# Layer-0 epilogue moves work from the Vector to the Scalar engine, x1 spills are divided over two queues, and the layer-1 residual h is recomputed instead of stored

A Trainium2 kernel in raw Bass, reviewed for correctness before it was run.

## The reference

~~~python
import numpy as np
import jax
import jax.numpy as jnp
def _softmax(x, axis=-1):
    return jax.nn.softmax(x, axis=axis)
def _gelu(x):
    return jax.nn.gelu(x, approximate=True)
def _silu(x):
    return jax.nn.silu(x)
def _sigmoid(x):
    return jax.nn.sigmoid(x)
def _layernorm(x, axis=-1, eps=1e-05):
    m = jnp.mean(x, axis=axis, keepdims=True)
    v = jnp.var(x, axis=axis, keepdims=True)
    return (x - m) / jnp.sqrt(v + eps)
def _scatter_add(tgt, idx, src, axis=0):
    return tgt.at[idx].add(src)
def _segment_sum(src, seg, n):
    return jax.ops.segment_sum(src, seg, n)
kernel_name = 'mk_adj_preln_d2_adj_r2_9b021c'
def setup_inputs(seed: int=0):
    np.random.seed(seed)
    _w = jnp.asarray
    def _rec_inputs():
        import jax
        import jax.numpy as jnp
        _gk = jax.random.key(seed)
        x = -0.0005207 + 1.001 * jax.random.normal(jax.random.fold_in(_gk, 1), (8192, 128), jnp.float32)
        _a = jax.random.bernoulli(jax.random.fold_in(_gk, 2), 0.00195312, (8192, 8192))
        _a = jnp.logical_or(_a, jnp.swapaxes(_a, -1, -2))
        _a = jnp.logical_or(_a, jnp.eye(8192, dtype=bool))
        adj = _a.astype(jnp.int32)
        return (x, adj)
    x, adj = _rec_inputs()
    def _L0_gnn_setup():
        import jax, jax.numpy as jnp
        import numpy as np
        N = 4096
        F_IN = 128
        F_OUT = 128
        ALPHA = 0.2
        NEG_BIG = -9000000000000000.0
        key = jax.random.key(seed)
        k1, k2, k3, k4 = jax.random.split(key, 4)
        h = jax.random.normal(k1, (N, F_IN), dtype=jnp.float32)
        adj = jax.random.randint(k2, (N, N), 0, 2, dtype=jnp.int32)
        W = jax.random.normal(k3, (F_IN, F_OUT), dtype=jnp.float32) * (1.414 / np.sqrt(F_IN))
        a = jax.random.normal(k4, (2 * F_OUT, 1), dtype=jnp.float32) * (1.414 / np.sqrt(2 * F_OUT))
        return {'h': h, 'adj': adj, 'W': W, 'a': a}
    _L0_gnn_all = _L0_gnn_setup()
    _L0_gnn_in = {k: v for k, v in _L0_gnn_all.items() if k in ('W', 'a')}
    del _L0_gnn_all
    def _L1_gnn_setup():
        import jax, jax.numpy as jnp
        import numpy as np
        N, D, H = (4096, 128, 128)
        KEEP_RATIO = 0.5
        TEMP = 1.0
        COS_EPS = 0.0001
        NEG = -9000000000000000.0
        def _cos_normalize(x):
            n = jnp.linalg.norm(x, axis=-1, keepdims=True)
            return x / jnp.maximum(n, COS_EPS)
        key = jax.random.key(seed)
        k1, k2, k3, k4 = jax.random.split(key, 4)
        features = jax.random.normal(k1, (N, D), dtype=jnp.float32)
        adj = jax.random.randint(k2, (N, N), 0, 2, dtype=jnp.int32)
        Wq = jax.random.normal(k3, (H, D), dtype=jnp.float32) * 0.001
        Wk = jax.random.normal(k4, (H, D), dtype=jnp.float32) * 0.001
        return {'features': features, 'adj': adj, 'Wq': Wq, 'Wk': Wk}
    _L1_gnn_all = _L1_gnn_setup()
    _L1_gnn_in = {k: v for k, v in _L1_gnn_all.items() if k in ('Wq', 'Wk')}
    del _L1_gnn_all
    return {'x': x, 'adj': adj, 'L0_gnn_W': _L0_gnn_in['W'], 'L0_gnn_a': _L0_gnn_in['a'], 'L1_gnn_Wq': _L1_gnn_in['Wq'], 'L1_gnn_Wk': _L1_gnn_in['Wk']}
def reference(x, adj, L0_gnn_W, L0_gnn_a, L1_gnn_Wq, L1_gnn_Wk):
    import jax
    import jax.numpy as jnp
    def _L0_gnn_ref(h, adj, W, a):
        import jax, jax.numpy as jnp
        import numpy as np
        N = 4096
        F_IN = 128
        F_OUT = 128
        ALPHA = 0.2
        NEG_BIG = -9000000000000000.0
        wh = h @ W
        wh1 = wh @ a[:F_OUT, :]
        wh2 = wh @ a[F_OUT:, :]
        e = wh1 + wh2.T
        e = jnp.where(e > 0, e, ALPHA * e)
        e = jnp.where(adj > 0, e, NEG_BIG)
        attention = jax.nn.softmax(e, axis=-1)
        h_prime = attention @ wh
        return jax.nn.elu(h_prime)
    def _L1_gnn_ref(features, adj, Wq, Wk):
        import jax, jax.numpy as jnp
        import numpy as np
        N, D, H = (4096, 128, 128)
        KEEP_RATIO = 0.5
        TEMP = 1.0
        COS_EPS = 0.0001
        NEG = -9000000000000000.0
        def _cos_normalize(x):
            n = jnp.linalg.norm(x, axis=-1, keepdims=True)
            return x / jnp.maximum(n, COS_EPS)
        Qn = _cos_normalize(features @ Wq.T)
        Kn = _cos_normalize(features @ Wk.T)
        raw_att = Kn @ Qn.T
        att = jnp.where(adj > 0, raw_att, NEG) * TEMP
        att = jax.nn.softmax(att, axis=1)
        prop_fea = att @ features
        adj_mask = (jnp.sum(adj, axis=1) > 0).astype(features.dtype)[:, None]
        prop_fea = adj_mask * prop_fea + (1.0 - adj_mask) * features
        return (1.0 - KEEP_RATIO) * prop_fea + KEEP_RATIO * features
    h = jnp.maximum(_layernorm(x, axis=-1), 0.0)
    x = x + _L0_gnn_ref(h, adj, L0_gnn_W, L0_gnn_a)
    h = jnp.maximum(_layernorm(x, axis=-1), 0.0)
    x = x + _L1_gnn_ref(h, adj, L1_gnn_Wq, L1_gnn_Wk)
    return x
_drawn_inputs = setup_inputs
def setup_inputs(seed=0):
    import zlib
    import numpy as np
    out = dict(_drawn_inputs(seed))
    spreads = {}
    factors = {}
    for name, (base, spread) in spreads.items():
        noise = np.random.default_rng([zlib.crc32(name.encode()), seed]).standard_normal(out[name].shape)
        drawn = base * np.exp(spread * noise) if base else spread * noise
        out[name] = jnp.asarray(drawn.astype(out[name].dtype))
    for name, factor in factors.items():
        out[name] = (out[name] * factor).astype(out[name].dtype)
    return out
~~~

## The kernel before

This version passed the check below.

Parts that the change does not touch are left out, as marked.

~~~python
import numpy as np
import concourse.bass as bass
from concourse import mybir
from contextlib import ExitStack
F32, F16, I32 = mybir.dt.float32, mybir.dt.float16, mybir.dt.int32
ALU = mybir.AluOpType
ACT = mybir.ActivationFunctionType
AX = mybir.AxisListType
N, D, P = 8192, 128, 128
T = N // P
IW = 512
NI = N // IW
NJ = T // 2
STEP = 2048
RING = 4
RING0 = 8
LAG = 3
C0 = 1024
NC0 = N // C0
IT0 = C0 // P
U0 = T // (STEP // C0)
G0 = U0 // RING0
IT1 = IW // P
G1 = T // (STEP // IW) // RING
VW = D + 2
UW = 2 * D + 2
TG = T // 4
X_GROUPS = (0, 2, 4, 8, 12, TG)
LEAD = 7
EPS = 1e-5
ALPHA = 0.2
LIFT = 10.0
LIFT_V = 4.0
BELOW = 1.0 - 2.0 ** -11
EMPTY = 2.0 ** -110
COS_EPS = 1e-4
ZT = 4
ZR = 4
TINY = 1e-30
LIFT_H = 64.0
W_TOP = 4096.0
EARLY = 4
FOLDS = (0, 16, 48, T)
LN = ("diff", "total", "m2", "dsq", "between", "var", "rstd", "nbias")
EPI0 = ("den", "neg", "elu", "x1", "stats") + LN + ("hi", "lo")
EPI1 = ("some", "max", "recip", "scale", "keep", "kept", "lows", "y")
def graph_layers(nc, x, adj, w, wt, a, wqk, wkq, out):
    ctx = ExitStack()
    with ctx:
        def sb(name, shape, dt=F32):
            return ctx.enter_context(nc.sbuf_tensor(name, shape, dt))
        def sem(name):
            return ctx.enter_context(nc.semaphore(name))
        a_rows = nc.dram_tensor("a_rows", [T, P], F32, kind="Internal").ap()
        x1_dram = nc.dram_tensor("x1_dram", [P, N], F32, kind="Internal").ap()
        h_dram = nc.dram_tensor("h_dram", [P, N], F32, kind="Internal").ap()
        k_rows = nc.dram_tensor("k_rows", [T, P], F32, kind="Internal").ap()
        ident = sb("ident", [P, P])
        ident16 = sb("ident16", [P, P], F16)
        w_scale = sb("w_scale", [P, 6])
        m_sb = sb("m_sb", [P, P])
        a_sb = sb("a_sb", [P, 2])
        wqk_sb = sb("wqk_sb", [P, 2 * D])
        empty_w = sb("empty_w", [P, P])
        v_sum = sb("v_sum", [P, D + 1])
# ... lines 66 to 120 left out
        bank = ctx.enter_context(nc.psum_tensor("bank", [P, 8, 512], F32))
# ... lines 122 to 147 left out
        s_vh = sem("values_high")
        s_vl = sem("values_low")
        s_adj = [sem(f"adj_in{k}") for k in range(RING0)]
        s_sg = sem("mask_ready")
        s_p = sem("weights_ready")
        s_used = sem("weights_used")
        s_free = sem("layer0_sums_read")
        s_pre = sem("sums_preset")
        s_ev = sem("epilogue0_vector")
        s_ea = sem("epilogue0_scalar")
        s_x1w = sem("x1_written")
        s_hw = sem("h_written")
        s_wkq = sem("wkq_in")
        s_m0 = sem("query_key_product_ready")
        s_wsum = sem("weight_sizes_summed")
        s_wtop = sem("weight_tops_ready")
        s_wk = sem("weight_split_step")
        s_ht = sem("ht_ready")
        s_hc = [sem("even_ht_copied"), sem("odd_ht_copied")]
        s_qk = sem("qk_ready")
        s_sq = sem("squares_ready")
# ... lines 169 to 227 left out
        def _(sp):
            def load_x(i):
                q = slice(X_GROUPS[i] * IW, X_GROUPS[i + 1] * IW)
                sp.dma_start(xs[:, q], x[:, q]).then_inc(s_x[i], 16)
            load_x(0)
            load_x(1)
            sp.dma_start(w_ext[:, 0:D], w).then_inc(s_w, 16)
            sp.dma_start(wt_sb[:, :], wt).then_inc(s_w, 16)
            sp.dma_start(a_sb[:, :], a).then_inc(s_w, 16)
            sp.dma_start(wqk_sb[:, :], wqk).then_inc(s_w, 16)
            for i in range(2, len(X_GROUPS) - 1):
                load_x(i)
            sp.dma_start(wkq_sb, wkq).then_inc(s_wkq, 16)
            adj_lanes = adj.rearrange("b j p n -> p b j n")
            def load0(c, j, k):
                sp.dma_start(slot(k, I32).rearrange("p (b j n) -> p b j n", b=2, j=1),
                             adj_lanes[:, bass.ds(2 * c, 2), bass.ds(j, 1), :]).then_inc(s_adj[k], 16)
            def load1(i, j, k):
                sp.dma_start(adj_ring[:, k, :].rearrange("p (b j n) -> p b j n", b=1, j=2),
                             adj_lanes[:, bass.ds(i, 1), bass.ds(2 * j, 2), :]).then_inc(s_adj[k], 16)
            for k in range(RING0):
                load0(0, k, k)
            sp.wait_ge(s_word, 2)
            sp.dma_start(a_rows[:, :], row_word).then_inc(s_aw, 16)
            sp.wait_ge(s_aw, 16)
            a_flat = a_rows.rearrange("t p -> (t p)")
            def load_r(c, par):
                row = a_flat[bass.ds(c * C0, C0)].rearrange("(o n) -> o n", o=1)
                sp.dma_start(r_ring[:, par, :], row.to_broadcast([P, C0])).then_inc(s_rin[par], 16)
            load_r(0, 0)
            def chunk(c, par):
                first = isinstance(c, int) and c == 0
                last = isinstance(c, int) and c == NC0 - 1
                def group(g):
                    for k in range(RING0):
                        sp.wait_ge(s_used, U0 * c + RING0 * (g - 1) + k + 1)
                        load0(c, RING0 * g + k, k)
                if not first:
                    group(0)
                if not (first or last):
                    sp.wait_ge(s_p, U0 * c)
                    load_r(c + 1, 1 - par)
                with sp.Fori(0, G0 - 2) as h:
                    group(h + 1)
                if first:
                    load_r(1, 1)
                group(G0 - 1)
            chunks0(chunk)
            for k in range(RING):
                sp.wait_ge(s_used, NC0 * U0 - RING0 + k + 1)
                load1(0, k, k)
            sp.wait_ge(s_rr, 1)
            sp.dma_start(k_rows[0:FOLDS[1], :], k_row_sb).then_inc(s_rw, 16)
            sp.wait_ge(s_rw, 16)
            sp.wait_ge(s_p, NC0 * U0)
            sp.dma_start(e_t, k_rows.rearrange("t p -> (t p)")[0:IW].rearrange("(o n) -> o n", o=1)
                         .to_broadcast([P, IW])).then_inc(s_rk, 16)
            def chunk1(i, par):
                first = isinstance(i, int) and i == 0
                def group(g):
                    for k in range(RING):
                        sp.wait_ge(s_m, RING * (G1 * i + g - 1) + k + 1)
                        load1(i, RING * g + k, k)
                if not first:
                    group(0)
                if first:
                    group(1)
                    sp.wait_ge(s_rr, 2)
                    sp.dma_start(k_rows[FOLDS[1]:T, :], k_rows_sb[FOLDS[1]:T, :]).then_inc(s_rw, 16)
                    for g in range(2, G1):
                        group(g)
# ... lines 299 to 303 left out
        def _(pool):
# ... lines 305 to 308 left out
            nc.gpsimd.memset(empty_w[:, :], EMPTY).then_inc(s_const, 1)
            nc.gpsimd.memset(u_buf[:, :, D:D + 2], 1.0).then_inc(s_const, 1)
            for g in range(TG):
                pool.wait_ge(s_stat, len(LN) * (g // 4 + 1))
                if g >= 2:
                    pool.wait_ge(s_h1t, g - 1)
                t = 4 * g + 3
                nc.gpsimd.tensor_scalar(h_ring[:, g % 2, 3 * P:4 * P], xs[:, t * P:(t + 1) * P],
                                        rstd[:, t:t + 1], nbias[:, t:t + 1], ALU.mult, ALU.add).then_inc(s_h1p, 1)
            pool.wait_ge(s_ab, 5)
            nc.gpsimd.partition_all_reduce(ab_top[:, :], ab_max[:, :], P, bass.bass_isa.ReduceOp.max).then_inc(s_top, 1)
            nc.gpsimd.tensor_copy(ident16[:, :], ident[:, :]).then_inc(s_ident, 1)
            pool.wait_ge(s_wsum, 2)
            nc.gpsimd.partition_all_reduce(w_scale[:, 2:4], w_scale[:, 0:2], P,
                                           bass.bass_isa.ReduceOp.max).then_inc(s_wtop, 1)
            for g in range(NI):
                pool.wait_ge(s_sq, g + 1)
# ... lines 326 to 331 left out
        def _(act):
            act.wait_ge(s_wa, 1)
            nc.scalar.activation(w_ext[:, D:VW], bank[:, 7, 0:2], ACT.Copy).then_inc(s_wa_sb, 1)
            def copy_h1t(g, start=False):
                act.wait_ge(s_h1t, g + 1)
# ... lines 337 to 368 left out
            act.wait_ge(s_vsum, 1)
            nc.scalar.activation(v_sum[:, 0:D], bank[:, 6, 0:D], ACT.Copy).then_inc(s_vsum, 1)
            act.wait_ge(s_at, 1)
            act.wait_ge(s_ab, 13)
            nc.scalar.activation(at_sb, bank[0:T, 7, 0:P], ACT.Exp, bias=shift[0:T, 1:2]).then_inc(s_atc, 1)
            nc.scalar.activation(th_col[:, :], th_col[:, :], ACT.Exp, bias=shift[:, 1:2]).then_inc(s_exp0, 1)
            act.wait_ge(s_ab, 16)
            nc.scalar.activation(f_col[:, :], f_col[:, :], ACT.Exp, bias=shift[:, 4:5]).then_inc(s_exp0, 1)
            def value_high(q):
                act.wait_ge(s_vz, q + 1)
                nc.scalar.activation(v2_tiles[:, ZT * q:ZT * q + ZT, 0:D + 1], vz_ring[:, q % ZR, :, :],
                                     ACT.Copy).then_inc(s_vh, 1)
            def sizes():
                act.wait_ge(s_w, 64)
                nc.scalar.activation(w_tmp[:, 0:2 * D], wqk_sb[:, :], ACT.Abs, accum_out=w_scale[:, 0:1]).then_inc(s_wsum, 1)
                act.wait_ge(s_m0, 1)
                nc.scalar.activation(m_sb[:, :], bank[:, 7, 0:D], ACT.Copy).then_inc(s_wk, 1)
                nc.scalar.activation(w_tmp[:, 2 * D:3 * D], bank[:, 7, 0:D], ACT.Abs, accum_out=w_scale[:, 1:2]).then_inc(s_wsum, 1)
            def preset(par):
# ... lines 388 to 392 left out
            def epilogue(c, par):
                at = lambda step: len(EPI0) * c + EPI0.index(step) + 1
                def quotient():
                    act.wait_ge(s_ev, at("den"))
                    for it in range(IT0):
                        ins = nc.scalar.activation(z_buf[:, it * P:(it + 1) * P], acc0(par, it)[:, 0:D], ACT.Copy,
                                                   scale=den[:, 0, it:it + 1])
                    ins.then_inc(s_free, 1)
                    if not (isinstance(c, int) and c == NC0 - 1):
                        act.wait_ge(s_free, c + 1)
                        act.nop(nofuse=True)
                        preset(par)
                def exponential():
                    act.wait_ge(s_ev, at("neg"))
                    nc.scalar.activation(e_buf, e_buf, ACT.Exp).then_inc(s_ea, 1)
                def root():
                    act.wait_ge(s_ev, at("x1"))
                    act.dma_start(x1_dram[:, bass.ds(c * C0, C0)], xs[:, bass.ds(c * C0, C0)]).then_inc(s_x1w, 16)
                    act.wait_ge(s_ev, at("var"))
                    nc.scalar.activation(small[:, 4, 0:IT0], small[:, 3, 0:IT0], ACT.Sqrt,
                                         scale=1.0 / (LIFT_H * LIFT_H)).then_inc(s_ea, 1)
                def normalised(lo=0, hi=IT0):
                    if lo == 0:
                        act.wait_ge(s_ev, at("nbias"))
                        if not (isinstance(c, int) and c == 0):
                            act.wait_ge(s_hw, 16 * c)
                    act.nop(nofuse=True)
                    for it in range(lo, hi):
                        ins = nc.scalar.activation(h_buf[:, it * P:(it + 1) * P], xs[:, bass.ds(c * C0 + it * P, P)],
                                                   ACT.Relu, bias=nbias[:, it:it + 1], scale=rstd[:, it:it + 1])
                    if hi < IT0:
                        return
                    ins.then_inc(s_ea, 1)
                    act.wait_ge(s_ea, 3 * c + 3)
                    act.dma_start(h_dram[:, bass.ds(c * C0, C0)], h_buf).then_inc(s_hw, 16)
                return quotient, exponential, root, normalised
            def chunk(c, par):
                first = isinstance(c, int) and c == 0
                if first:
                    parts = {2 * (q - ZR) + 2: (lambda q=q: value_high(q)) for q in range(ZR, T // ZT)}
                    parts[25] = lambda: preset(1)
                    value_high(0)
                    value_high(1)
                    mask0(0, 1)
                    for q in range(2, ZR):
                        value_high(q)
                else:
                    parts = dict(zip((5, 9, 13, 17), epilogue(c - 1, 1 - par)))
                    if c == 1:
                        parts[24] = sizes
                for u in range(2 if first else 0, U0):
                    mask0(c, u)
                    if u in parts:
                        parts[u]()
            chunks0(chunk)
            act.wait_ge(s_x1w, 16 * (NC0 - 1))
            def copy_ht(g):
                act.wait_ge(s_ht, g + 1)
                nc.scalar.activation(both(g), ht_bank(g).rearrange("p (s n) -> p s n", s=2), ACT.Copy).then_inc(s_hc[0], 1)
            def square(g):
                act.wait_ge(s_qk, g + 1)
                if g >= 2:
                    act.wait_ge(s_hs, g - 1)
                nc.scalar.activation(sq_ring[:, g % 2, :], qk_banks(g), ACT.Square).then_inc(s_sq, 1)
            def roots(b):
                act.wait_ge(s_red, FOLDS[b + 1] // 4)
                cols = norms[:, :, FOLDS[b]:FOLDS[b + 1]]
                nc.scalar.activation(cols, cols, ACT.Sqrt).then_inc(s_nr, 1)
            def key_high(i):
                act.wait_ge(s_ks, i + 1)
                nc.scalar.activation(k_buf[:, 0, i * IW:(i + 1) * IW], e_t, ACT.Copy).then_inc(s_hi, 1)
            def load_factors(i):
                act.wait_ge(s_lo, i)
                act.wait_ge(s_rw, 16 if i * IT1 < FOLDS[1] else 32)
                row = k_rows.rearrange("t p -> (t p)")[i * IW:(i + 1) * IW].rearrange("(o n) -> o n", o=1)
                act.dma_start(e_t, row.to_broadcast([P, IW])).then_inc(s_rk, 16)
# ... lines 469 to 487 left out
            copy_ht(10)
            square(8)
            normalised(0, IT0 // 2)
            square(9)
            normalised(IT0 // 2, IT0)
            key_high(0)
            square(10)
            square(11)
            roots(1)
            act.wait_ge(s_x1w, 16 * NC0)
            copy_ht(12)
            copy_ht(14)
            for g in range(12, NI):
                square(g)
            roots(2)
            nc.scalar.activation(warm[:, :], ident[:, 0:1], ACT.Exp)
            act.wait_ge(s_hw, 16 * NC0)
            def exps(n, k, halves=(0, 1)):
                for hf in halves:
                    act.wait_ge(s_s, 2 * n + hf + 1)
                    for m in range(2):
                        j = 4 * (n % (T // 4)) + 2 * hf + m
                        ins = nc.scalar.activation(p_ring[:, k, (2 * hf + m) * IW:(2 * hf + m + 1) * IW],
                                                   bank[:, 2 * hf + m, :], ACT.Exp, scale=q_scale[:, j:j + 1])
                    ins.then_inc(s_e, 1)
            def high_part(n, k):
                act.wait_ge(s_m, n + 1)
                nc.scalar.activation(hl_buf[:, 0, k, :], p_ring[:, k, :], ACT.Copy).then_inc(s_ph, 1)
            def epilogue1(i, par):
                at = lambda step: len(EPI1) * i + EPI1.index(step) + 1
                def quotient():
                    act.wait_ge(s_fv, at("scale"))
                    act.wait_ge(s_lo, min(i + 3, NI))
                    for it in range(IT1):
                        ins = nc.scalar.activation(e_t[:, it * P:(it + 1) * P], acc1(par, it)[:, 0:D], ACT.Copy,
                                                   scale=den[:, 3, it:it + 1])
                    ins.then_inc(s_ofree, 1)
                def store():
                    act.wait_ge(s_fv, at("y"))
                    act.dma_start(out[:, bass.ds(i * IW, IW)], e_y).then_inc(s_out, 16)
                return quotient, store
            def residual(i):
                act.dma_start(e_x1, x1_dram[:, bass.ds(i * IW, IW)]).then_inc(s_fin, 16)
                act.dma_start(e_h, h_dram[:, bass.ds(i * IW, IW)]).then_inc(s_fin, 16)
            def chunk1(i, par):
                first = isinstance(i, int) and i == 0
                parts = {}
                if not first:
                    quotient, store = epilogue1(i - 1, 1 - par)
                    parts = {(0, 2): lambda: key_high(i + 1), (1, 1): quotient, (2, 1): store, (2, 2): lambda: residual(i),
                             (2, 3): lambda: load_factors(i + 2)}
                    if i + 1 >= NI:
                        parts.pop((0, 2))
                    if i + 2 >= NI:
                        parts.pop((2, 3))
                else:
                    parts = {(0, 0): lambda: load_factors(1), (1, 2): lambda: key_high(1), (2, 1): lambda: load_factors(2)}
                for g in range(G1):
                    for k in range(RING):
                        n = RING * (G1 * i + g) + k
                        exps(n, k)
                        if not (first and g == k == 0):
                            high_part(n - 1, (k - 1) % RING)
                        if (g, k) in parts:
                            parts[g, k]()
            act.wait_ge(s_nf, 3 * len(FOLDS) - 4)
            residual(0)
            chunks1(chunk1)
# ... lines 556 to 560 left out
        def _(dve):
            V = nc.vector
            def variance(stats, lo, hi, at, done):
                me, mo = stats[:, lo:hi, 1], stats[:, lo:hi, 4]
                qe, qo = stats[:, lo:hi, 2], stats[:, lo:hi, 5]
                diff, total, sq, var = (small[:, i, lo:hi] for i in range(4))
                V.tensor_tensor(diff, me, mo, ALU.subtract).then_inc(done, 1)
                V.tensor_tensor(total, me, mo, ALU.add).then_inc(done, 1)
                V.tensor_tensor(sq, qe, qo, ALU.add).then_inc(done, 1)
                dve.wait_ge(done, at("m2"))
                V.tensor_tensor(var, diff, diff, ALU.mult).then_inc(done, 1)
                dve.wait_ge(done, at("dsq"))
                V.tensor_scalar(var, var, 0.25, EPS, ALU.mult, ALU.add).then_inc(done, 1)
                dve.wait_ge(done, at("between"))
                V.scalar_tensor_tensor(var, sq, 1.0 / D, var, ALU.mult, ALU.add).then_inc(done, 1)
            def scale_bias(lo, hi, at, done):
                V.reciprocal(rstd[:, lo:hi], small[:, 4, lo:hi]).then_inc(done, 1)
                dve.wait_ge(done, at("rstd"))
                V.scalar_tensor_tensor(nbias[:, lo:hi], small[:, 1, lo:hi], -0.5, rstd[:, lo:hi],
                                       ALU.mult, ALU.mult).then_inc(done, 1)
            def norm1(g):
                if g >= 2:
                    dve.wait_ge(s_h1t, g - 1)
                for k in range(3):
                    t = 4 * g + k
                    ins = V.tensor_scalar(h_ring[:, g % 2, k * P:(k + 1) * P], xs[:, t * P:(t + 1) * P],
                                          rstd[:, t:t + 1], nbias[:, t:t + 1], ALU.mult, ALU.add)
                ins.then_inc(s_h1, 1)
            ln_at = lambda q: (lambda step: len(LN) * q + LN.index(step) + 1)
            def statistics(g):
                if g >= TG:
                    return
                if g in X_GROUPS:
                    dve.wait_ge(s_x[X_GROUPS.index(g)], 16)
                for t in range(4 * g, 4 * g + 4):
                    ins = V.bn_stats(stats1[:, t, :], xs[:, t * P:(t + 1) * P])
# ... lines 597 to 606 left out
            quarter_scales(0)
            dve.wait_ge(s_stat, len(LN))
            norm1(0)
            norm1(1)
            for g in range(4, LEAD):
                statistics(g)
            for g in range(TG - 2):
                q = g // 4 + 1
                if g % 4 == 2 and q < 4:
                    dve.wait_ge(s_stat, len(LN) * (q + 1))
                norm1(g + 2)
                if g % 4 == 1 and q < 4:
# ... lines 619 to 622 left out
            dve.wait_ge(s_whc, T // 4)
            V.tensor_scalar(ab_col[:, 0, :], v0[:, :, D], 1.0 - ALPHA, None, ALU.mult).then_inc(s_ab, 1)
            V.tensor_scalar(ab_col[:, 1, :], v0[:, :, D + 1], ALPHA - 1.0, None, ALU.mult).then_inc(s_ab, 1)
            V.reduce_max(ab_max[:, 2:3], v0[:, :, D + 1], AX.X).then_inc(s_ab, 1)
            dve.wait_ge(s_ab, 2)
# ... lines 628 to 633 left out
            top_a, top_nb, top_b = (ab_top[:, i:i + 1] for i in range(3))
            V.tensor_scalar(ab_col[:, 0, :], ab_col[:, 0, :], top_nb, None, ALU.min).then_inc(s_ab, 1)
            V.tensor_tensor(shift[:, 0:1], top_a, top_nb, ALU.min).then_inc(s_ab, 1)
            V.tensor_scalar(th_col[:, :], ab_col[:, 1, :], top_a, None, ALU.min).then_inc(s_ab, 1)
            V.tensor_scalar(f_col[:, :], ab_col[:, 1, :], top_a, 0.0, ALU.subtract, ALU.max).then_inc(s_ab, 1)
            V.scalar_tensor_tensor(shift[:, 2:3], top_b, ALPHA - 1.0, top_a, ALU.mult, ALU.subtract).then_inc(s_ab, 1)
# ... lines 640 to 646 left out
            V.tensor_scalar(shift[:, 4:5], shift[:, 3:4], -1.0, LIFT_V, ALU.mult, ALU.add).then_inc(s_ab, 1)
            def split_words(word, x, done, first):
                halves = word.bitcast(F16).rearrange("p (n s) -> p n s", s=2)
                V.tensor_scalar(halves[:, :, 1], x, BELOW, None, ALU.mult).then_inc(done, 1)
                dve.wait_ge(done, first)
                V.tensor_tensor(halves[:, :, 0], x, halves[:, :, 1], ALU.subtract).then_inc(done, 1)
            dve.wait_ge(s_atc, 1)
            split_words(row_word, at_sb, s_word, 1)
# ... lines 655 to 668 left out
                                ALU.subtract).then_inc(s_vl, 1)
            def epilogue(c, par):
                at = lambda step: len(EPI0) * c + EPI0.index(step) + 1
                def denominators():
                    dve.wait_ge(s_used, U0 * (c + 1))
                    for b in range(3):
                        g = acc0_group(par, b)
                        ins = V.reciprocal(den[:, 0, 3 * b:3 * b + g.shape[1]], g[:, :, D])
                    ins.then_inc(s_ev, 1)
                def negative():
                    dve.wait_ge(s_free, c + 1)
                    V.tensor_scalar(e_buf, z_buf, 0.0, None, ALU.min).then_inc(s_ev, 1)
                def residual():
                    dve.wait_ge(s_ea, 3 * c + 1)
                    V.scalar_tensor_tensor(z_buf, z_buf, 0.0, e_buf, ALU.max, ALU.add).then_inc(s_ev, 1)
                    dve.wait_ge(s_ev, at("elu"))
                    x1 = xs[:, bass.ds(c * C0, C0)]
                    V.scalar_tensor_tensor(x1, z_buf, -1.0, x1, ALU.add, ALU.add).then_inc(s_ev, 1)
                def moments():
                    dve.wait_ge(s_ev, at("x1"))
                    dve.nop(nofuse=True)
                    for it in range(IT0):
                        ins = V.bn_stats(stats2[:, it, :], xs[:, bass.ds(c * C0 + it * P, P)])
                    ins.then_inc(s_ev, 1)
                    dve.wait_ge(s_ev, at("stats"))
                    variance(stats2, 0, IT0, at, s_ev)
                def scales():
                    dve.wait_ge(s_ea, 3 * c + 2)
                    scale_bias(0, IT0, at, s_ev)
                def split():
                    dve.wait_ge(s_ea, 3 * c + 3)
                    h8 = h_buf.rearrange("p (t f) -> p t f", f=D)
                    hi = u_buf[:, bass.ds(c * IT0, IT0), 0:D]
                    V.tensor_copy(hi, h8).then_inc(s_ev, 1)
                    dve.wait_ge(s_ev, at("hi"))
                    V.tensor_tensor(u_buf[:, bass.ds(c * IT0, IT0), D + 2:UW], h8, hi, ALU.subtract).then_inc(s_ev, 1)
                return denominators, negative, residual, moments, scales, split
            def split_weights():
                dve.wait_ge(s_wtop, 1)
                tops, scales = w_scale[:, 2:4], w_scale[:, 4:6]
                V.tensor_scalar(tops, tops, TINY, 1.0 / W_TOP, ALU.max, ALU.mult).then_inc(s_wk, 1)
                dve.wait_ge(s_wk, 2)
                V.reciprocal(scales, tops).then_inc(s_wk, 1)
                dve.wait_ge(s_wk, 3)
                for src, tmp, col in ((wqk_sb, 0, 4), (m_sb, 2 * D, 5)):
                    n = src.shape[1]
# ... lines 715 to 717 left out
                for src, tmp, col in ((wqk_sb, 0, 4), (m_sb, 2 * D, 5)):
                    n = src.shape[1]
                    V.scalar_tensor_tensor(w_tmp16[:, 2 * tmp + n:2 * tmp + 2 * n], src[:, :], w_scale[:, col:col + 1],
                                           w_tmp16[:, 2 * tmp:2 * tmp + n], ALU.mult, ALU.subtract).then_inc(s_wk, 1)
                V.tensor_scalar(w_scale[:, 0:1], w_scale[:, 4:5], LIFT_H * COS_EPS, None, ALU.mult).then_inc(s_wk, 1)
                V.tensor_tensor(w_scale[:, 1:2], w_scale[:, 4:5], w_scale[:, 4:5], ALU.mult).then_inc(s_wk, 1)
                dve.wait_ge(s_wk, 9)
# ... lines 725 to 727 left out
            def chunk(c, par):
                first = isinstance(c, int) and c == 0
                if first:
                    parts = {2 * (q - ZR) + 1: (lambda q=q: value_scaled(q)) for q in range(ZR, T // ZT)}
                    parts |= {2 * (q - ZR) + 2: (lambda q=q: value_low(q)) for q in range(ZR, T // ZT)}
                    value_scaled(0)
                    for q in range(1, ZR):
                        value_scaled(q)
                        value_low(q - 1)
                    value_low(ZR - 1)
                else:
                    parts = dict(zip((3, 7, 10, 11, 15, 19), epilogue(c - 1, 1 - par)))
                    if c == 1:
                        parts[27] = split_weights
                dve.wait_ge(s_rin[par], 8 * c + 16 - 8 * par)
                dve.nop(nofuse=True)
                for u in range(U0):
                    k = u % RING0
                    n = U0 * c + u
                    dve.wait_ge(s_sg, n + 1)
                    dve.nop(nofuse=True)
                    for jj in range(2):
                        half = words0(k)[:, :, jj, :]
                        ins = V.scalar_tensor_tensor(half, r_ring[:, par, :].rearrange("p (b n) -> p b n", b=2),
                                                     th_word[:, 2 * u + jj:2 * u + jj + 1], half, ALU.max, ALU.mult)
                    ins.then_inc(s_p, 1)
                    if u in parts:
                        parts[u]()
            chunks0(chunk)
            dve.wait_ge(s_x1w, 16 * (NC0 - 1))
            def copy_ht(g):
                dve.wait_ge(s_ht, g + 1)
                V.tensor_copy(both(g), ht_bank(g).rearrange("p (s n) -> p s n", s=2)).then_inc(s_hc[1], 1)
            def norm_sums(g):
                dve.wait_ge(s_hs, g + 1)
                V.reduce_sum(norms[:, :, 4 * g:4 * g + 4].rearrange("p s t -> p t s"),
                             half_ring[:, g % 2, :].rearrange("p (t s f) -> p t s f", t=4, s=2), AX.X).then_inc(s_red, 1)
            def factors(b):
                dve.wait_ge(s_nr, b + 1)
                cols = slice(FOLDS[b], FOLDS[b + 1])
                V.tensor_scalar(norms[:, :, cols], norms[:, :, cols], w_scale[:, 0:1], None, ALU.max).then_inc(s_nf, 1)
                dve.wait_ge(s_nf, 3 * b + 1)
                V.reciprocal(k_scale[:, cols], norms[:, 1, cols])
                V.reciprocal(q_scale[:, cols], norms[:, 0, cols]).then_inc(s_nf, 1)
                dve.wait_ge(s_nf, 3 * b + 2)
                V.tensor_scalar(k_scale[:, cols], k_scale[:, cols], w_scale[:, 1:2], None, ALU.mult).then_inc(s_nf, 1)
            def copy_rows(b):
                dve.wait_ge(s_tr, b + 1)
# ... lines 776 to 778 left out
                    V.tensor_copy(k_rows_sb, bank[0:T, 7, 0:P]).then_inc(s_rr, 1)
            def key_scaled(i):
                dve.wait_ge(s_kt, i + 1)
                dve.wait_ge(s_rk, 16 * (i + 1))
                V.tensor_tensor(e_t, key_bank(i), e_t, ALU.mult).then_inc(s_ks, 1)
            def key_low(i):
                dve.wait_ge(s_hi, i + 1)
                V.tensor_tensor(k_buf[:, 1, i * IW:(i + 1) * IW], e_t, k_buf[:, 0, i * IW:(i + 1) * IW],
                                ALU.subtract).then_inc(s_lo, 1)
            denominators, negative, residual, moments, scales, split = epilogue(NC0 - 1, 1)
            copy_ht(1)
            norm_sums(0)
            norm_sums(1)
            copy_ht(3)
            norm_sums(2)
            norm_sums(3)
            copy_ht(5)
            factors(0)
            denominators()
            copy_rows(0)
            negative()
            copy_ht(7)
            residual()
            norm_sums(4)
            norm_sums(5)
            moments()
            copy_ht(9)
            norm_sums(6)
            scales()
            norm_sums(7)
            copy_ht(11)
            key_scaled(0)
            norm_sums(8)
            split()
            key_low(0)
            for g in range(9, 12):
                norm_sums(g)
            factors(1)
            dve.wait_ge(s_x1w, 16 * NC0)
            copy_ht(13)
            copy_ht(15)
            for g in range(12, NI):
                norm_sums(g)
            factors(2)
            def mask(n, k, turn):
                dve.wait_ge(s_e, 2 * n + 2)
                dve.wait_ge(s_adj[k], 16 * (SN0 + turn + 1))
                V.scalar_tensor_tensor(p_ring[:, k, :], adj_ring[:, k, :], 0.0, p_ring[:, k, :],
# ... lines 827 to 831 left out
            def epilogue1(i, par):
# ... lines 833 to 836 left out
                def factors():
                    dve.wait_ge(s_pv, RING * G1 * (i + 1))
                    V.tensor_scalar(c22(1), s, 0.0, 0.5 / LIFT_H, ALU.is_gt, ALU.mult).then_inc(s_fv, 1)
                    V.tensor_scalar(c22(0), s, TINY, None, ALU.max).then_inc(s_fv, 1)
                    dve.wait_ge(s_fv, at("max"))
                    V.reciprocal(c4(2), c4(0)).then_inc(s_fv, 1)
                    dve.wait_ge(s_fv, at("recip"))
                    V.tensor_tensor(c4(3), c4(2), c4(1), ALU.mult).then_inc(s_fv, 1)
                    V.tensor_scalar(c4(0), c4(1), -1.0, 1.0 / LIFT_H, ALU.mult, ALU.add).then_inc(s_fv, 1)
                def kept():
                    dve.wait_ge(s_fv, at("keep"))
                    dve.wait_ge(s_fin, 32 * (i + 1))
                    if i == 0:
                        dve.wait_ge(s_rw, 32)
                    else:
                        dve.wait_ge(s_out, 16 * i)
                    for it in range(IT1):
                        f = slice(it * P, (it + 1) * P)
                        ins = V.scalar_tensor_tensor(e_y[:, f], e_h[:, f], den[:, 0, it:it + 1], e_x1[:, f],
                                                     ALU.mult, ALU.add)
                    ins.then_inc(s_fv, 1)
                def total():
                    dve.wait_ge(s_fv, at("kept"))
                    dve.wait_ge(s_ofree, i + 1)
                    for it in range(0, IT1, 2):
# ... lines 862 to 864 left out
                    ins.then_inc(s_fv, 1)
                    dve.wait_ge(s_fv, at("lows"))
                    V.tensor_tensor(e_y, e_y, e_t, ALU.add).then_inc(s_fv, 1)
                return factors, kept, total
# ... lines 869 to 894 left out
        def _(pe):
# ... lines 896 to 898 left out
            pe.wait_ge(s_ident, 2)
            def transpose(dst, src, done):
                for k in range(4):
                    f = slice(k * P, (k + 1) * P)
                    ins = nc.tensor.transpose(dst[:, f], src[:, f], ident[:, :])
                ins.then_inc(done, 1)
            def t1(g, r, start=False):
                pe.wait_ge(s_h1, g + 1)
# ... lines 907 to 1088 left out
def kernel(x, adj, L0_gnn_W, L0_gnn_a, L1_gnn_Wq, L1_gnn_Wk):
# ... lines 1090 to 1104 left out
    args = [nc.dram_tensor(n, v.shape, mybir.dt.from_np(v.dtype), kind="ExternalInput").ap() for n, v in arrays.items()]
    args.append(nc.dram_tensor("out", (P, N), F32, kind="ExternalOutput").ap())
# ... lines 1107 to 1111 left out
~~~

## The change

The change relieves the Vector engine and DRAM traffic around the layer-0 epilogue. The Scalar engine now forms the negative part for ELU as Relu(-z) followed by Exp(-·), and it writes the high fp16 half of h. The scaled h no longer goes to DRAM: the layer-norm scale and bias of all 64 tiles are kept, and layer 1 rebuilds h from the reloaded x1. Spills of x1 are divided between the Scalar queue (chunks 0, 4, 7) and the SP queue (the other five), with one semaphore per pair of chunks that a group of transposed copies overwrites.

~~~diff
--- before.py
+++ after.py
@@ -39,11 +39,13 @@
 TINY = 1e-30
 LIFT_H = 64.0
 W_TOP = 4096.0
 EARLY = 4
+X1_EARLY = (0, 4, 7)
+X1_LATE = (1, 5, 2, 6, 3)
 FOLDS = (0, 16, 48, T)
 LN = ("diff", "total", "m2", "dsq", "between", "var", "rstd", "nbias")
-EPI0 = ("den", "neg", "elu", "x1", "stats") + LN + ("hi", "lo")
+EPI0 = ("den", "elu", "x1", "stats") + LN + ("lo",)
 EPI1 = ("some", "max", "recip", "scale", "keep", "kept", "lows", "y")
 def graph_layers(nc, x, adj, w, wt, a, wqk, wkq, out):
     ctx = ExitStack()
     with ctx:
@@ -52,9 +54,8 @@
         def sem(name):
             return ctx.enter_context(nc.semaphore(name))
         a_rows = nc.dram_tensor("a_rows", [T, P], F32, kind="Internal").ap()
         x1_dram = nc.dram_tensor("x1_dram", [P, N], F32, kind="Internal").ap()
-        h_dram = nc.dram_tensor("h_dram", [P, N], F32, kind="Internal").ap()
         k_rows = nc.dram_tensor("k_rows", [T, P], F32, kind="Internal").ap()
         ident = sb("ident", [P, P])
         ident16 = sb("ident16", [P, P], F16)
         w_scale = sb("w_scale", [P, 6])
@@ -153,11 +154,13 @@
         s_used = sem("weights_used")
         s_free = sem("layer0_sums_read")
         s_pre = sem("sums_preset")
         s_ev = sem("epilogue0_vector")
+        s_neg = sem("negative_part_ready")
+        s_uh = sem("h_high_ready")
         s_ea = sem("epilogue0_scalar")
-        s_x1w = sem("x1_written")
-        s_hw = sem("h_written")
+        s_x1w = [sem(f"x1_written{p}") for p in range(NC0 // 2)]
+        s_eh = sem("residual_h_ready")
         s_wkq = sem("wkq_in")
         s_m0 = sem("query_key_product_ready")
         s_wsum = sem("weight_sizes_summed")
         s_wtop = sem("weight_tops_ready")
@@ -272,8 +275,11 @@
                 if first:
                     load_r(1, 1)
                 group(G0 - 1)
             chunks0(chunk)
+            for c in X1_LATE:
+                sp.wait_ge(s_ev, len(EPI0) * c + EPI0.index("x1") + 1)
+                sp.dma_start(x1_dram[:, c * C0:(c + 1) * C0], xs[:, c * C0:(c + 1) * C0]).then_inc(s_x1w[c % (NC0 // 2)], 16)
             for k in range(RING):
                 sp.wait_ge(s_used, NC0 * U0 - RING0 + k + 1)
                 load1(0, k, k)
             sp.wait_ge(s_rr, 1)
@@ -402,30 +408,34 @@
                         act.wait_ge(s_free, c + 1)
                         act.nop(nofuse=True)
                         preset(par)
                 def exponential():
-                    act.wait_ge(s_ev, at("neg"))
-                    nc.scalar.activation(e_buf, e_buf, ACT.Exp).then_inc(s_ea, 1)
+                    act.wait_ge(s_free, c + 1)
+                    nc.scalar.activation(e_buf, z_buf, ACT.Relu, scale=-1.0).then_inc(s_neg, 1)
+                    act.wait_ge(s_neg, c + 1)
+                    nc.scalar.activation(e_buf, e_buf, ACT.Exp, scale=-1.0).then_inc(s_ea, 1)
                 def root():
-                    act.wait_ge(s_ev, at("x1"))
-                    act.dma_start(x1_dram[:, bass.ds(c * C0, C0)], xs[:, bass.ds(c * C0, C0)]).then_inc(s_x1w, 16)
+                    if c in X1_EARLY:
+                        act.wait_ge(s_ev, at("x1"))
+                        act.dma_start(x1_dram[:, bass.ds(c * C0, C0)], xs[:, bass.ds(c * C0, C0)]).then_inc(
+                            s_x1w[c % (NC0 // 2)], 16)
                     act.wait_ge(s_ev, at("var"))
                     nc.scalar.activation(small[:, 4, 0:IT0], small[:, 3, 0:IT0], ACT.Sqrt,
                                          scale=1.0 / (LIFT_H * LIFT_H)).then_inc(s_ea, 1)
                 def normalised(lo=0, hi=IT0):
                     if lo == 0:
                         act.wait_ge(s_ev, at("nbias"))
-                        if not (isinstance(c, int) and c == 0):
-                            act.wait_ge(s_hw, 16 * c)
                     act.nop(nofuse=True)
                     for it in range(lo, hi):
                         ins = nc.scalar.activation(h_buf[:, it * P:(it + 1) * P], xs[:, bass.ds(c * C0 + it * P, P)],
-                                                   ACT.Relu, bias=nbias[:, it:it + 1], scale=rstd[:, it:it + 1])
+                                                   ACT.Relu, bias=nbias[:, c * IT0 + it:c * IT0 + it + 1],
+                                                   scale=rstd[:, c * IT0 + it:c * IT0 + it + 1])
                     if hi < IT0:
                         return
                     ins.then_inc(s_ea, 1)
                     act.wait_ge(s_ea, 3 * c + 3)
-                    act.dma_start(h_dram[:, bass.ds(c * C0, C0)], h_buf).then_inc(s_hw, 16)
+                    nc.scalar.activation(u_buf[:, bass.ds(c * IT0, IT0), 0:D], h_buf.rearrange("p (t f) -> p t f", f=D),
+                                         ACT.Copy).then_inc(s_uh, 1)
                 return quotient, exponential, root, normalised
             def chunk(c, par):
                 first = isinstance(c, int) and c == 0
                 if first:
@@ -444,10 +454,10 @@
                     mask0(c, u)
                     if u in parts:
                         parts[u]()
             chunks0(chunk)
-            act.wait_ge(s_x1w, 16 * (NC0 - 1))
             def copy_ht(g):
+                act.wait_ge(s_x1w[g // 4], 32)
                 act.wait_ge(s_ht, g + 1)
                 nc.scalar.activation(both(g), ht_bank(g).rearrange("p (s n) -> p s n", s=2), ACT.Copy).then_inc(s_hc[0], 1)
             def square(g):
                 act.wait_ge(s_qk, g + 1)
@@ -493,16 +503,14 @@
             key_high(0)
             square(10)
             square(11)
             roots(1)
-            act.wait_ge(s_x1w, 16 * NC0)
             copy_ht(12)
             copy_ht(14)
             for g in range(12, NI):
                 square(g)
             roots(2)
             nc.scalar.activation(warm[:, :], ident[:, 0:1], ACT.Exp)
-            act.wait_ge(s_hw, 16 * NC0)
             def exps(n, k, halves=(0, 1)):
                 for hf in halves:
                     act.wait_ge(s_s, 2 * n + hf + 1)
                     for m in range(2):
@@ -527,22 +535,28 @@
                     act.dma_start(out[:, bass.ds(i * IW, IW)], e_y).then_inc(s_out, 16)
                 return quotient, store
             def residual(i):
                 act.dma_start(e_x1, x1_dram[:, bass.ds(i * IW, IW)]).then_inc(s_fin, 16)
-                act.dma_start(e_h, h_dram[:, bass.ds(i * IW, IW)]).then_inc(s_fin, 16)
+            def residual_h(i):
+                act.wait_ge(s_fin, 16 * (i + 1))
+                for it in range(IT1):
+                    f, t = slice(it * P, (it + 1) * P), i * IT1 + it
+                    ins = nc.scalar.activation(e_h[:, f], e_x1[:, f], ACT.Relu, bias=nbias[:, t:t + 1], scale=rstd[:, t:t + 1])
+                ins.then_inc(s_eh, 1)
             def chunk1(i, par):
                 first = isinstance(i, int) and i == 0
                 parts = {}
                 if not first:
                     quotient, store = epilogue1(i - 1, 1 - par)
-                    parts = {(0, 2): lambda: key_high(i + 1), (1, 1): quotient, (2, 1): store, (2, 2): lambda: residual(i),
+                    parts = {(0, 2): lambda: key_high(i + 1), (1, 1): quotient, (2, 1): store, (2, 2): lambda: residual(i), (3, 2): lambda: residual_h(i),
                              (2, 3): lambda: load_factors(i + 2)}
                     if i + 1 >= NI:
                         parts.pop((0, 2))
                     if i + 2 >= NI:
                         parts.pop((2, 3))
                 else:
-                    parts = {(0, 0): lambda: load_factors(1), (1, 2): lambda: key_high(1), (2, 1): lambda: load_factors(2)}
+                    parts = {(0, 0): lambda: load_factors(1), (1, 2): lambda: key_high(1), (2, 1): lambda: load_factors(2),
+                             (2, 2): lambda: residual_h(0)}
                 for g in range(G1):
                     for k in range(RING):
                         n = RING * (G1 * i + g) + k
                         exps(n, k)
@@ -572,12 +586,13 @@
                 dve.wait_ge(done, at("dsq"))
                 V.tensor_scalar(var, var, 0.25, EPS, ALU.mult, ALU.add).then_inc(done, 1)
                 dve.wait_ge(done, at("between"))
                 V.scalar_tensor_tensor(var, sq, 1.0 / D, var, ALU.mult, ALU.add).then_inc(done, 1)
-            def scale_bias(lo, hi, at, done):
-                V.reciprocal(rstd[:, lo:hi], small[:, 4, lo:hi]).then_inc(done, 1)
+            def scale_bias(lo, hi, at, done, base=0):
+                to = slice(base + lo, base + hi)
+                V.reciprocal(rstd[:, to], small[:, 4, lo:hi]).then_inc(done, 1)
                 dve.wait_ge(done, at("rstd"))
-                V.scalar_tensor_tensor(nbias[:, lo:hi], small[:, 1, lo:hi], -0.5, rstd[:, lo:hi],
+                V.scalar_tensor_tensor(nbias[:, to], small[:, 1, lo:hi], -0.5, rstd[:, to],
                                        ALU.mult, ALU.mult).then_inc(done, 1)
             def norm1(g):
                 if g >= 2:
                     dve.wait_ge(s_h1t, g - 1)
@@ -674,11 +689,8 @@
                     for b in range(3):
                         g = acc0_group(par, b)
                         ins = V.reciprocal(den[:, 0, 3 * b:3 * b + g.shape[1]], g[:, :, D])
                     ins.then_inc(s_ev, 1)
-                def negative():
-                    dve.wait_ge(s_free, c + 1)
-                    V.tensor_scalar(e_buf, z_buf, 0.0, None, ALU.min).then_inc(s_ev, 1)
                 def residual():
                     dve.wait_ge(s_ea, 3 * c + 1)
                     V.scalar_tensor_tensor(z_buf, z_buf, 0.0, e_buf, ALU.max, ALU.add).then_inc(s_ev, 1)
                     dve.wait_ge(s_ev, at("elu"))
@@ -693,17 +705,16 @@
                     dve.wait_ge(s_ev, at("stats"))
                     variance(stats2, 0, IT0, at, s_ev)
                 def scales():
                     dve.wait_ge(s_ea, 3 * c + 2)
-                    scale_bias(0, IT0, at, s_ev)
+                    scale_bias(0, IT0, at, s_ev, c * IT0)
                 def split():
                     dve.wait_ge(s_ea, 3 * c + 3)
                     h8 = h_buf.rearrange("p (t f) -> p t f", f=D)
                     hi = u_buf[:, bass.ds(c * IT0, IT0), 0:D]
-                    V.tensor_copy(hi, h8).then_inc(s_ev, 1)
-                    dve.wait_ge(s_ev, at("hi"))
+                    dve.wait_ge(s_uh, c + 1)
                     V.tensor_tensor(u_buf[:, bass.ds(c * IT0, IT0), D + 2:UW], h8, hi, ALU.subtract).then_inc(s_ev, 1)
-                return denominators, negative, residual, moments, scales, split
+                return denominators, residual, moments, scales, split
             def split_weights():
                 dve.wait_ge(s_wtop, 1)
                 tops, scales = w_scale[:, 2:4], w_scale[:, 4:6]
                 V.tensor_scalar(tops, tops, TINY, 1.0 / W_TOP, ALU.max, ALU.mult).then_inc(s_wk, 1)
@@ -735,9 +746,9 @@
                         value_scaled(q)
                         value_low(q - 1)
                     value_low(ZR - 1)
                 else:
-                    parts = dict(zip((3, 7, 10, 11, 15, 19), epilogue(c - 1, 1 - par)))
+                    parts = dict(zip((3, 10, 11, 15, 19), epilogue(c - 1, 1 - par)))
                     if c == 1:
                         parts[27] = split_weights
                 dve.wait_ge(s_rin[par], 8 * c + 16 - 8 * par)
                 dve.nop(nofuse=True)
@@ -753,10 +764,10 @@
                     ins.then_inc(s_p, 1)
                     if u in parts:
                         parts[u]()
             chunks0(chunk)
-            dve.wait_ge(s_x1w, 16 * (NC0 - 1))
             def copy_ht(g):
+                dve.wait_ge(s_x1w[g // 4], 32)
                 dve.wait_ge(s_ht, g + 1)
                 V.tensor_copy(both(g), ht_bank(g).rearrange("p (s n) -> p s n", s=2)).then_inc(s_hc[1], 1)
             def norm_sums(g):
                 dve.wait_ge(s_hs, g + 1)
@@ -784,9 +795,9 @@
             def key_low(i):
                 dve.wait_ge(s_hi, i + 1)
                 V.tensor_tensor(k_buf[:, 1, i * IW:(i + 1) * IW], e_t, k_buf[:, 0, i * IW:(i + 1) * IW],
                                 ALU.subtract).then_inc(s_lo, 1)
-            denominators, negative, residual, moments, scales, split = epilogue(NC0 - 1, 1)
+            denominators, residual, moments, scales, split = epilogue(NC0 - 1, 1)
             copy_ht(1)
             norm_sums(0)
             norm_sums(1)
             copy_ht(3)
@@ -795,9 +806,8 @@
             copy_ht(5)
             factors(0)
             denominators()
             copy_rows(0)
-            negative()
             copy_ht(7)
             residual()
             norm_sums(4)
             norm_sums(5)
@@ -813,9 +823,8 @@
             key_low(0)
             for g in range(9, 12):
                 norm_sums(g)
             factors(1)
-            dve.wait_ge(s_x1w, 16 * NC0)
             copy_ht(13)
             copy_ht(15)
             for g in range(12, NI):
                 norm_sums(g)
@@ -844,9 +853,9 @@
                     V.tensor_tensor(c4(3), c4(2), c4(1), ALU.mult).then_inc(s_fv, 1)
                     V.tensor_scalar(c4(0), c4(1), -1.0, 1.0 / LIFT_H, ALU.mult, ALU.add).then_inc(s_fv, 1)
                 def kept():
                     dve.wait_ge(s_fv, at("keep"))
-                    dve.wait_ge(s_fin, 32 * (i + 1))
+                    dve.wait_ge(s_eh, i + 1)
                     if i == 0:
                         dve.wait_ge(s_rw, 32)
                     else:
                         dve.wait_ge(s_out, 16 * i)
~~~

## The check

The check is the build for the chip, then a run in the instruction-level simulator with its race detector on. The run must end, and the outputs must be finite and agree with the reference within bounds. The ways it can end:

A. it passes
B. a data race: two accesses to the same memory (SBUF, PSUM or DRAM) that nothing orders, a PSUM bank conflict among them
C. a semaphore race: a wait that different increments can meet, or an increment or clear that is not ordered with a wait and can change what the wait sees
D. deadlock or hang: instructions wait on each other for ever, whether the build finds the cycle, the simulator stops, or the run times out
E. NaN or inf turns up in an output or on the way
F. wrong values: finite, but they differ from the reference by more than the check allows
G. a read of memory that was never written or still holds another tile's data, or an access out of bounds
H. the build refuses the kernel: no space, an operand or instruction that the hardware rules do not allow, or a check of the builder such as low-precision accumulation
I. the chip stops the program with an error

## The review, before the run

**s_ev counts.** `EPI0` now has 4 + 8 + 1 = 13 names. Vector increments per epilogue are den 1, elu and x1 2, stats 1, `variance` 6, `scale_bias` 2, lo 1, which makes 13 in the order of the names. `at(...)` and the SP wait `len(EPI0) * c + EPI0.index("x1") + 1` therefore agree. `s_ea` stays at three per chunk. `s_neg` and `s_uh` rise once per chunk and are waited at `c + 1`.

**e_buf and z_buf.** ACT now writes `e_buf`, which Vector's elu of the previous chunk reads. ACT has passed `at("var")` and `at("nbias")` of that chunk, both after elu, so the overwrite is ordered. The read of `z_buf` waits `s_free >= c + 1`, and the in-place Exp waits `s_neg`. Vector's dropped `s_free` wait is covered by `s_ea >= 3c + 1`, since ACT reaches that Exp only after `s_free`. This also protects `den` from the next reciprocal. exp(-max(-z, 0)) equals exp(min(z, 0)).

**u_buf high half.** ACT waits `s_ea >= 3c + 3`, then copies `h_buf`; Vector's subtract waits `s_uh`. A consumer that waits for "lo" therefore also sees the high half. The next chunk's write of `h_buf` waits that chunk's nbias, which follows "lo" here.

**x1 spills.** `s_x1w[p]` collects chunks p and p + 4: 0 and 4 from ACT, 1/5 and 2/6 from SP, 7 from ACT with 3 from SP. Every wait is for the full 32, so no partial mixture satisfies it. If `both(g)` is an fp16 [2, N] view over `xs`, group g covers fp32 columns 256g..256g+255 in each half. Those are chunks g//4 and 4 + g//4, which matches `s_x1w[g // 4]`. The old extra wait just before `copy_ht(12)` fits this layout. Vector overwrites chunk 7 only after `split()` has waited for ACT's reads.

**Progress.** The SP late loop waits only for epilogues up to chunk 6, the last of which runs inside chunk 7, and they need nothing that SP issues later. ACT's spill of chunk 7 sits in `root`, and `copy_ht(12)` comes after `normalised`. Within a chunk the Vector parts 3, 10, 11, 15, 19 alternate with ACT's 5, 9, 13, 17 without a cycle.

**Residual in layer 1.** `G1` is 4, so the key (3, 2) exists. Each `residual` adds 16 to `s_fin`, matching `16 * (i + 1)`. `kept` waits `s_eh >= i + 1`, which also carries the `e_x1` DMA. Reuse of `e_x1` and `e_h` for block i follows `store`, which waits "y" of i - 1. ACT's `copy_ht` calls have waited on all four spill semaphores before `residual(0)` reads DRAM. Dropping `s_hw` is safe: no DMA reads `h_buf` now, and `s_uh`, then `s_nf`, order its last readers before `residual(0)`.

**rstd and nbias.** They were already indexed by t up to 63, so columns `c * IT0 + it` fit. t = 4i + it is the same tile numbering. First-layer readers finished before `s_whc` was met. x1 returns in fp32 with the same scale and bias, so `e_h` equals the old stored h, LIFT_H included.

**Least trust.** The hidden allocations deserve it: columns 8 to 63 of `rstd` and `nbias` must now survive into layer 1, so an alias there would corrupt values. Next is `c in X1_EARLY`, which needs plain-integer chunks. The existing `if c == 1` already depends on that. Hidden uses of `s_hw`, or old counts of `s_fin`, would also break, but nothing visible suggests any.

**Build rules.** There are a net five more semaphores. The Scalar engine writes fp16 to SBUF, not PSUM. Relu is in every table set (the Trainium skill, "ScalarE: Activation LUTs").

A 87%, B 4%, C 1%, D 2%, E 0.5%, F 3%, G 0.5%, H 2%, I 0%.

Forecast: A

## The result

The version passed the check. It also gave the right result on a Trainium2 chip.

## Why

Visible lines close the review's points on counts and order; the hidden allocations it trusted least are covered by the result alone. The check passed with the race detector on, and the chip gave the right result.

**Vector event count.** `EPI0` lost "neg" and "hi", and the increments behind both went with them: `negative()` is gone and the `V.tensor_copy(hi, h8)` moved to ACT. Thirteen names match thirteen increments per epilogue. Leaving "hi" in the tuple without its increment would make every later `at(...)` one too high per chunk. In chunk 1 ACT's wait for "den" could then never be met, because Vector's next increment waits for ACT's Exp.

**Same-engine chain on ACT.** Relu writes `e_buf`, and Exp reads and rewrites it. `act.wait_ge(s_neg, c + 1)` stands between them. Without it, a read after write on one engine would rest on program order alone.

**z_buf and den without `negative()`.** The old Vector wait on `s_free` is gone. Vector now waits `s_ea >= 3 * c + 1`. ACT raises that count only at the Exp, which follows its own `act.wait_ge(s_free, c + 1)`. So Vector's elu write to `z_buf`, and the next reciprocal into `den`, still come after the quotient.

**High half of h.** ACT writes `u_buf[..., 0:D]` and Vector subtracts it after `dve.wait_ge(s_uh, c + 1)`. "lo" follows that wait, so a consumer that waits for "lo" has both halves. The next chunk's `normalised` waits `at("nbias")`, a later `s_ev` value than this "lo", so `h_buf` is not overwritten early.

**x1 spills.** Chunks p and p + 4 raise `s_x1w[p]` by 16 each, and every visible wait is for 32. The total is reached only when both transfers have landed, whichever queue finishes first. A wait for 16 on `s_x1w[3]` could be met by chunk 3 from SP or by chunk 7 from ACT, which is a semaphore race. ACT's spill of chunk 7 stands in `root`. That call is in lines left out, but `normalised`, which needs `root` through `scales` and "nbias", comes before `copy_ht(12)`. SP's late spills wait only for epilogues up to chunk 6, the last of which Vector runs inside chunk 7. Neither side waits for something behind itself.

**Rebuilt residual.** `residual_h(i)` uses `nbias[:, t:t + 1]` and `rstd[:, t:t + 1]` with `t = i * IT1 + it`. This works because `scale_bias(0, IT0, at, s_ev, c * IT0)` gives each chunk its own eight columns; seven times eight plus eight is 64. Without the `base`, columns 0 to 7 would hold the last chunk's values and columns 8 to 63 those of the first layer norm, and the outputs would be finite and wrong.

`s_fin` now rises by 16 per block, and its wait moved from Vector's `kept` to ACT's `residual_h` and was cut to `16 * (i + 1)`. Keeping `32 * (i + 1)` would leave block 0 waiting for a second load. ACT issues that load only later, so ACT would stop at its own wait.

`e_x1` is refilled in `residual(i)` at (2, 2). That comes after `store` at (2, 1), which waits for "y" of the previous block.

**Not settled by the print.** The view `both(g)`, the allocations of `rstd` and `nbias`, the aliases of `e_h` and `e_x1`, any PE waits on `s_ev`, and Vector's layer-1 order are left out. The pass covers them only as a whole. The slips described here were not run.

## On a chip

The chip run gave the right result, so no doubt about the values remains for that run; it does not show that the order would hold under every timing. The two spills that share a semaphore from different queues are the place to think of: the Trainium skill, "DMA: Bandwidth & Descriptors", says partial counts say nothing about which bytes have landed, and the code waits for the full 32. No speed is shown for either version.

## The review in hindsight

The review forecast A at 87% and was right. The deciding step was to recount each semaphore against the new tuple and the new number of transfers: "which makes 13 in the order of the names", "Every wait is for the full 32, so no partial mixture satisfies it", and "Each `residual` adds 16 to `s_fin`".

The other strong step was to ask what the deleted Vector wait used to protect. It found the replacement chain from `s_free` through ACT's Exp to `s_ea >= 3c + 1`, for `z_buf` and for `den`.

The match between `s_x1w[g // 4]` and the columns that `both(g)` overwrites was stated under an "If", because that view is left out. The position of the old wait before `copy_ht(12)` supported it. The place named as least trusted, the columns of `rstd` and `nbias` that now have to survive into layer 1, was a fair choice, and the result shows no clash there. No real flaw appears.

## What to carry to other kernels

When work moves from one engine to another, list what each deleted wait protected besides its obvious operand, and find the chain that now carries it. When names leave a step tuple or a transfer leaves a block, recount every increment and every wait that is computed from them. When a stored value is replaced by recomputation, check that the small parameters it needs are no longer overwritten per chunk. Where two transfers that nothing orders share a semaphore, a wait for less than their full sum does not tell which of them has landed.
